# Filler matmuls on the tensor engine at the first tile, the last tile and the tail of the attention and FFN block

A Trainium2 kernel in raw Bass, reviewed for correctness before it was run.

## The reference

~~~python
import numpy as np
import jax
import jax.numpy as jnp
def _softmax(x, axis=-1):
    return jax.nn.softmax(x, axis=axis)
def _gelu(x):
    return jax.nn.gelu(x, approximate=True)
def _silu(x):
    return jax.nn.silu(x)
def _sigmoid(x):
    return jax.nn.sigmoid(x)
def _layernorm(x, axis=-1, eps=1e-05):
    m = jnp.mean(x, axis=axis, keepdims=True)
    v = jnp.var(x, axis=axis, keepdims=True)
    return (x - m) / jnp.sqrt(v + eps)
def _scatter_add(tgt, idx, src, axis=0):
    return tgt.at[idx].add(src)
def _segment_sum(src, seg, n):
    return jax.ops.segment_sum(src, seg, n)
kernel_name = 'mk_audio_tower_d1_tok_audfeat2048_r4_64c16b'
def setup_inputs(seed: int=0):
    np.random.seed(seed)
    _w = jnp.asarray
    def _rec_inputs():
        import jax
        import jax.numpy as jnp
        _rk = jax.random.key(seed)
        x = 0.000106427 + 1.00001 * jax.random.normal(jax.random.fold_in(_rk, 1), (64, 96, 512), jnp.float32)
        return x
    x = _rec_inputs()
    def _L0_tok_setup():
        import jax, jax.numpy as jnp
        import numpy as np
        key = jax.random.key(seed)
        N, C, T = (64, 128, 512)
        qkv = jax.random.normal(key, (N, 3 * C, T), dtype=jnp.float32)
        return {'qkv': qkv}
    _L0_tok_all = _L0_tok_setup()
    _L0_tok_in = {k: v for k, v in _L0_tok_all.items() if k in ()}
    del _L0_tok_all
    def _L0_attn_setup():
        import jax, jax.numpy as jnp
        import numpy as np
        HEADS, KV_HEADS, HEAD_DIM = (16, 4, 128)
        WINDOW, ROPE_THETA, EPS = (128, 10000.0, 1e-06)
        def _rms_norm(x, w):
            xf = x.astype(jnp.float32)
            y = xf * jax.lax.rsqrt(jnp.mean(xf * xf, axis=-1, keepdims=True) + EPS)
            return (y * (1.0 + w.astype(jnp.float32))).astype(x.dtype)
        def _rope_cos_sin(T, dtype):
            inv_freq = 1.0 / ROPE_THETA ** (jnp.arange(0, HEAD_DIM, 2, dtype=jnp.float32) / HEAD_DIM)
            pos = jnp.arange(T, dtype=jnp.float32)
            freqs = pos[:, None] * inv_freq[None, :]
            emb = jnp.concatenate([freqs, freqs], axis=-1)
            return (emb.astype(dtype), emb)
        def _rotate_half(x):
            x1, x2 = jnp.split(x, 2, axis=-1)
            return jnp.concatenate([-x2, x1], axis=-1)
        key = jax.random.key(seed)
        ks = jax.random.split(key, 7)
        B, T, D = (2, 512, 512)
        s = lambda k, shape, fan: jax.random.normal(k, shape, jnp.float32) * fan ** (-0.5)
        return {'x': jax.random.normal(ks[0], (B, T, D), jnp.float32), 'Wq': s(ks[1], (HEADS * HEAD_DIM, D), D), 'Wk': s(ks[2], (KV_HEADS * HEAD_DIM, D), D), 'Wv': s(ks[3], (KV_HEADS * HEAD_DIM, D), D), 'Wo': s(ks[4], (D, HEADS * HEAD_DIM), HEADS * HEAD_DIM), 'qn_w': jax.random.normal(ks[5], (HEAD_DIM,), jnp.float32) * 0.02, 'kn_w': jax.random.normal(ks[6], (HEAD_DIM,), jnp.float32) * 0.02}
    _L0_attn_all = _L0_attn_setup()
    _L0_attn_in = {k: v for k, v in _L0_attn_all.items() if k in ('Wq', 'Wk', 'Wv', 'Wo', 'qn_w', 'kn_w')}
    del _L0_attn_all
    def _L0_ffn_setup():
        import jax, jax.numpy as jnp
        import numpy as np
        EPS = 1e-08
        def _quantize(w):
            gamma = jnp.mean(jnp.abs(w))
            return jnp.clip(jnp.round(w / (gamma + EPS)), -1.0, 1.0)
        def _bitlinear(x, w):
            return jnp.matmul(x, _quantize(w).T)
        key = jax.random.key(seed)
        k1, k2, k3, k4 = jax.random.split(key, 4)
        d, h = (512, 1408)
        x = jax.random.normal(k1, (4, 512, d), dtype=jnp.float32)
        w1 = jax.random.normal(k2, (h, d), dtype=jnp.float32)
        w2 = jax.random.normal(k3, (h, d), dtype=jnp.float32)
        w3 = jax.random.normal(k4, (d, h), dtype=jnp.float32)
        return {'x': x, 'w1': w1, 'w2': w2, 'w3': w3}
    _L0_ffn_all = _L0_ffn_setup()
    _L0_ffn_in = {k: v for k, v in _L0_ffn_all.items() if k in ('w1', 'w2', 'w3')}
    del _L0_ffn_all
    return {'x': x, 'L0_attn_Wq': _L0_attn_in['Wq'], 'L0_attn_Wk': _L0_attn_in['Wk'], 'L0_attn_Wv': _L0_attn_in['Wv'], 'L0_attn_Wo': _L0_attn_in['Wo'], 'L0_attn_qn_w': _L0_attn_in['qn_w'], 'L0_attn_kn_w': _L0_attn_in['kn_w'], 'L0_ffn_w1': _L0_ffn_in['w1'], 'L0_ffn_w2': _L0_ffn_in['w2'], 'L0_ffn_w3': _L0_ffn_in['w3']}
def reference(x, L0_attn_Wq, L0_attn_Wk, L0_attn_Wv, L0_attn_Wo, L0_attn_qn_w, L0_attn_kn_w, L0_ffn_w1, L0_ffn_w2, L0_ffn_w3):
    import jax
    import jax.numpy as jnp
    def _L0_tok_ref(qkv):
        import jax, jax.numpy as jnp
        import numpy as np
        ch = qkv.shape[1] // 3
        q, k, v = jnp.split(qkv, 3, axis=1)
        scale = 1.0 / np.sqrt(np.sqrt(ch)).astype(np.float32)
        weight = jnp.einsum('bct,bcs->bts', q * scale, k * scale)
        weight = jax.nn.softmax(weight.astype(jnp.float32), axis=-1).astype(weight.dtype)
        return jnp.einsum('bts,bcs->bct', weight, v)
    def _L0_attn_ref(x, Wq, Wk, Wv, Wo, qn_w, kn_w):
        import jax, jax.numpy as jnp
        import numpy as np
        HEADS, KV_HEADS, HEAD_DIM = (16, 4, 128)
        WINDOW, ROPE_THETA, EPS = (128, 10000.0, 1e-06)
        def _rms_norm(x, w):
            xf = x.astype(jnp.float32)
            y = xf * jax.lax.rsqrt(jnp.mean(xf * xf, axis=-1, keepdims=True) + EPS)
            return (y * (1.0 + w.astype(jnp.float32))).astype(x.dtype)
        def _rope_cos_sin(T, dtype):
            inv_freq = 1.0 / ROPE_THETA ** (jnp.arange(0, HEAD_DIM, 2, dtype=jnp.float32) / HEAD_DIM)
            pos = jnp.arange(T, dtype=jnp.float32)
            freqs = pos[:, None] * inv_freq[None, :]
            emb = jnp.concatenate([freqs, freqs], axis=-1)
            return (emb.astype(dtype), emb)
        def _rotate_half(x):
            x1, x2 = jnp.split(x, 2, axis=-1)
            return jnp.concatenate([-x2, x1], axis=-1)
        B, T, D = x.shape
        H, Hkv, Dh = (HEADS, KV_HEADS, HEAD_DIM)
        G = H // Hkv
        q = (x @ Wq.T).reshape(B, T, H, Dh).transpose(0, 2, 1, 3)
        k = (x @ Wk.T).reshape(B, T, Hkv, Dh).transpose(0, 2, 1, 3)
        v = (x @ Wv.T).reshape(B, T, Hkv, Dh).transpose(0, 2, 1, 3)
        q = _rms_norm(q, qn_w)
        k = _rms_norm(k, kn_w)
        emb_c, emb_f = _rope_cos_sin(T, x.dtype)
        cos = jnp.cos(emb_f).astype(x.dtype)[None, None]
        sin = jnp.sin(emb_f).astype(x.dtype)[None, None]
        q = q * cos + _rotate_half(q) * sin
        k = k * cos + _rotate_half(k) * sin
        q = q * Dh ** (-0.5)
        qg = q.reshape(B, Hkv, G, T, Dh)
        scores = jnp.einsum('bhgtd,bhkd->bhgtk', qg.astype(jnp.float32), k.astype(jnp.float32))
        dist = jnp.arange(T)[:, None] - jnp.arange(T)[None, :]
        mask = (dist >= 0) & (dist <= WINDOW)
        scores = jnp.where(mask[None, None, None], scores, jnp.finfo(jnp.float32).min)
        att = jax.nn.softmax(scores, axis=-1).astype(x.dtype)
        ctx = jnp.einsum('bhgtk,bhkd->bhgtd', att, v)
        out = ctx.reshape(B, H, T, Dh).transpose(0, 2, 1, 3).reshape(B, T, H * Dh)
        return out @ Wo.T
    def _L0_ffn_ref(x, w1, w2, w3):
        import jax, jax.numpy as jnp
        import numpy as np
        EPS = 1e-08
        def _quantize(w):
            gamma = jnp.mean(jnp.abs(w))
            return jnp.clip(jnp.round(w / (gamma + EPS)), -1.0, 1.0)
        def _bitlinear(x, w):
            return jnp.matmul(x, _quantize(w).T)
        x1 = _bitlinear(x, w1)
        x2 = _bitlinear(x, w2)
        hidden = jax.nn.sigmoid(x1) * x2
        return _bitlinear(hidden, w3)
    h = _L0_tok_ref(x)
    h = h + _L0_attn_ref(_layernorm(h, axis=-1), L0_attn_Wq, L0_attn_Wk, L0_attn_Wv, L0_attn_Wo, L0_attn_qn_w, L0_attn_kn_w)
    h = h + _L0_ffn_ref(_layernorm(h, axis=-1), L0_ffn_w1, L0_ffn_w2, L0_ffn_w3)
    return h
_drawn_inputs = setup_inputs
def setup_inputs(seed=0):
    import zlib
    import numpy as np
    out = dict(_drawn_inputs(seed))
    spreads = {}
    factors = {}
    for name, (base, spread) in spreads.items():
        noise = np.random.default_rng([zlib.crc32(name.encode()), seed]).standard_normal(out[name].shape)
        drawn = base * np.exp(spread * noise) if base else spread * noise
        out[name] = jnp.asarray(drawn.astype(out[name].dtype))
    for name, factor in factors.items():
        out[name] = (out[name] * factor).astype(out[name].dtype)
    return out
~~~

## The kernel before

This version passed the check below.

Parts that the change does not touch are left out, as marked.

~~~python
import numpy as np
import concourse.bass as bass
from concourse import mybir
from contextlib import ExitStack
FP32 = mybir.dt.float32
F32R = mybir.dt.float32r
F16 = mybir.dt.float16
I32 = mybir.dt.int32
ALU = mybir.AluOpType
ACT = mybir.ActivationFunctionType
AX = mybir.AxisListType
MAX_OP = bass.bass_isa.ReduceOp.max
ADD_OP = bass.bass_isa.ReduceOp.add
B, CH, T = 64, 32, 512
P = 128
GB = P // CH
NG = B // GB
NT = T // P
STEPS = GB * NT
DMA = 16
START = 1
TOK_SCALE = float(np.float32(1.0 / np.sqrt(np.sqrt(32.0)))) ** 2
D = 512
KD = D // P
HEADS, KV, HD = 16, 4, 128
FF = 1408
Q_AT, K_AT, V_AT, O_AT = 0, KD * HEADS * HD, KD * (HEADS + KV) * HD, KD * (HEADS + 2 * KV) * HD
ATTN_W = O_AT + HEADS * D
FFN_W = 3 * KD * FF
ATTN_PARTS = ((Q_AT, K_AT), (K_AT, V_AT), (V_AT, O_AT), (O_AT, ATTN_W))
A_CHUNK, F_CHUNK = 1024, FF
A_CHUNKS, F_CHUNKS = ATTN_W // A_CHUNK, FFN_W // F_CHUNK
LN_EPS, RMS_EPS, GAMMA_EPS = 1e-5, 1e-6, 1e-8
X_SCALE = 2.0 ** 11
class Weights:
    def __init__(self, sb):
        self.attn = sb("attn_slots", [P, (A_CHUNKS + 1) * A_CHUNK])
        self.ffn = sb("ffn_w", [P, FFN_W], F16)
        self.scale = sb("w_scale", [P, 4])
        self.eps_q, self.eps_k = sb("eps_q", [P, 1]), sb("eps_k", [P, 1])
        self.o_unscale = sb("o_unscale", [P, 1])
        self.halves = self.attn[:, :].bitcast(F16)
    def raw(self, c):
        return self.attn[:, (c + 1) * A_CHUNK:(c + 2) * A_CHUNK]
    def half(self, at, n, low):
        c, off = divmod(at, A_CHUNK)
        start = (2 * c + low) * A_CHUNK + off
        return self.halves[:, start:start + n]
    def hi(self, at, n):
        return self.half(at, n, 0)
    def lo(self, at, n):
# ... lines 52 to 54 left out
LOOK, MAXIMA_AT, PICK_ROW = 6, 2, 9
# ... lines 56 to 64 left out
def token_attention(nc, qk, vt, h1, ident_in, W, w_attn, w_ffn):
    with ExitStack() as ctx:
        def sb(name, shape, dt=FP32):
            return ctx.enter_context(nc.sbuf_tensor(name, shape, dt))
        def pb(name):
            return ctx.enter_context(nc.psum_tensor(name, [P, T], FP32))
        def sem(name):
            return ctx.enter_context(nc.semaphore(name))
        NB, NV, NE, NS = 3, 2, 3 * GB, 3
        QP = [sb(f"q_parts{n}", [P, GB, T], F32R) for n in range(NB)]
        KP = [sb(f"k_parts{n}", [P, GB, T], F32R) for n in range(NB)]
        VT = [sb(f"v_t{n}", [P, NT, P]) for n in range(NV)]
        raw = sb("qk_raw", [P, 2, T])
        high, low = sb("qk_high", [P, 2, T], F32R), sb("qk_low", [P, 2, T], F32R)
        E = sb("exps", [P, NE, T])
# ... lines 80 to 94 left out
        S = [pb(f"score_rows{n}") for n in range(NS)]
        ST = [pb(f"score_cols{n}") for n in range(3)]
        OUT = pb("tok_out")
        DEN = pb("tok_den")
        NA = 8
# ... lines 100 to 116 left out
        COPIES = 6 * DMA
        MAX_AT = 2 + STEPS - LOOK
        TAKE = 1
        PICK_AT, SPREAD_AT = 4, 5
        VALUES_AT = [7, 9, 10, 11, 13, 15, 16, 17]
        SPLIT_AT = 14
        EARLY = 14
        MEASURE_AT, CONVERT_AT = [12, 16], [11, 16]
        MEASURED = 6
        SCALED = 14
        A_MEASURED = [range(4 * g, 4 * g + 4) if g < A_CHUNKS // 4 else () for g in range(NG)]
        F_MEASURED = [range(2 * g, 2 * g + 2) if g < MEASURED else () for g in range(NG)]
        A_CONVERTED = [range(2 * (g - MEASURED), 2 * (g - MEASURED) + 2) if g >= MEASURED else () for g in range(NG)]
        F_CONVERTED = [()] * MEASURED + [(0,), (1,), (2,), (3,), (4,), (5,), (6, 7), (8, 9), (10,), (11,)]
# ... lines 131 to 206 left out
        def _(pool):
# ... lines 208 to 214 left out
            def attn_low(c):
                pool.wait_ge(a_hi, c + 1)
                nc.gpsimd.tensor_tensor(W.lo(c * A_CHUNK, A_CHUNK), W.raw(c), W.hi(c * A_CHUNK, A_CHUNK), ALU.subtract
                                        ).then_inc(a_lo, 1)
            def reduce_partitions():
# ... lines 220 to 238 left out
        def _(act):
# ... lines 240 to 254 left out
            def attn_high(c):
                act.wait_ge(a_scaled, c + 1)
                if c > 0:
                    act.wait_ge(a_lo, c)
                nc.scalar.copy(W.hi(c * A_CHUNK, A_CHUNK), W.raw(c)).then_inc(a_hi, 1)
            for g in range(3):
                split_high(g)
# ... lines 262 to 281 left out
        def _(dve):
# ... lines 283 to 311 left out
            def largest(c):
                dve.wait_ge(a_in[c % NA], DMA * (c // NA + 1))
                nc.vector.tensor_reduce(amax[:, c:c + 1], W.raw(c), AX.X, ALU.max, apply_absolute_value=True
                                        ).then_inc(a_stat, 1)
            def below(c):
# ... lines 317 to 323 left out
            def scales():
                dve.wait_ge(a_stat, A_CHUNKS)
                dve.wait_ge(f_stat, F_CHUNKS)
                for m, (lo, hi) in enumerate(ATTN_PARTS):
                    nc.vector.tensor_reduce(amax4[:, m:m + 1], amax[:, lo // A_CHUNK:hi // A_CHUNK], AX.X, ALU.max
                                            ).then_inc(folded, 1)
                for m in range(3):
# ... lines 331 to 347 left out
                link(nc.vector.tensor_scalar(W.o_unscale[:, :], tmp[:, 0:1], 2.0 ** -15, None, ALU.mult))
                for m, (lo, hi) in enumerate(ATTN_PARTS):
                    n = (hi - lo) // A_CHUNK
                    last = nc.vector.tensor_copy(scale_of[:, lo // A_CHUNK:hi // A_CHUNK],
                                                 W.scale[:, m:m + 1].to_broadcast([P, n]))
                link(last)
                link(nc.vector.tensor_scalar(tmp[:, 0:3], fsum_all[:, :], 1.0 / (FF * D), GAMMA_EPS, ALU.mult, ALU.add))
                for m in range(3):
                    of = slice(m * KD, (m + 1) * KD)
                    mean = tmp[:, m:m + 1].to_broadcast([P, KD])
                    link(nc.vector.tensor_scalar(thr_of[:, of], mean, 0.5, None, ALU.mult))
                    last = nc.vector.tensor_scalar(nthr_of[:, of], mean, -0.5, None, ALU.mult)
                link(last)
            def weights(g, k):
                if k in (1, 5, 9, 13) and A_MEASURED[g]:
# ... lines 363 to 378 left out
            for g in range(NG):
# ... lines 380 to 385 left out
                for k in range(EARLY):
# ... lines 387 to 393 left out
                    if k == PICK_ROW:
                        finish(g)
        @block.tensor
        def _(pe):
            def enter_ring(n):
# ... lines 399 to 401 left out
            def rows(g, k):
                b, t = k // NT, k % NT
                if k == 0:
                    pe.wait_ge(stacked, COPIES * (g + 1))
                bank = enter_ring(ring["row", g, k])
                nc.tensor.matmul(bank[:, :], QP[g % NB][0:3 * CH, b, t * P:(t + 1) * P], KP[g % NB][0:3 * CH, b, :],
                                 start=True, stop=True).then_inc(s_full, 1)
            def transpose_maxima(g):
                pe.wait_ge(max_split, 2 * (g + 1))
                bank = enter_ring(ring["max", g])
                nc.tensor.matmul(bank[0:2 * STEPS, 0:P], max_parts[:, :, :].bitcast(FP32), ident[:, :],
                                 start=True, stop=True).then_inc(s_full, 1)
            def pick(g):
                pe.wait_ge(sums_out, 2 * g + 1)
                bank = enter_ring(ring["pick", g])
                first = ident[:, :].rearrange("p (b c) -> p b c", c=CH)[:, :, 0]
                for i in range(NT):
                    last = nc.tensor.matmul(bank[:, i * GB:(i + 1) * GB], den[:, i * P:(i + 1) * P], first,
                                            start=True, stop=True)
                last.then_inc(s_full, 1)
            def cols(g, u):
                n = STEPS * g + u
# ... lines 424 to 426 left out
                if n >= 3:
                    pe.wait_ge(exp_done, n - 2)
                nc.tensor.matmul(ST[n % 3][:, :], KP[g % NB][0:3 * CH + 2, b, i * P:(i + 1) * P],
                                 QP[g % NB][0:3 * CH + 2, b, :], start=True, stop=True).then_inc(st_done, 1)
            def values(g, i, sums):
                if i == 0 and sums and g > 0:
                    pe.wait_ge(h_done, g)
                if i == 0 and not sums:
                    if g > 0:
                        pe.wait_ge(sums_out, 2 * g)
                    pe.wait_ge(v_in[g % NV], DMA * (g // NV + 1))
                pe.wait_ge(exp_done, STEPS * g + GB * (i + 1))
                for b in range(GB):
                    into, by = (DEN, ones[:, :]) if sums else (OUT, VT[g % NV][:, i, b * CH:(b + 1) * CH])
                    last = nc.tensor.matmul(into[b * CH:(b + 1) * CH, :], by, E[:, (STEPS * g + GB * i + b) % NE, :],
                                            start=(i == 0), stop=(i == NT - 1))
                if sums:
                    last.then_inc(pv_done, 1)
            def spread_inverses(g):
                pe.wait_ge(s_free, ring["pick", g] + 1)
                for i in range(NT):
                    for b in range(GB):
                        last = nc.tensor.matmul(DEN[b * CH:(b + 1) * CH, i * P:(i + 1) * P],
                                                rden[:, i, b:b + 1].to_broadcast([P, CH]), ident[:, :],
                                                start=True, stop=True)
                last.then_inc(spread, 1)
            def step(g, u):
                if u < MAX_AT and g + 1 < NG:
# ... lines 455 to 483 left out
TOK = 64 * 32
NTT = TOK // P
SEQ = 32
BT = P // SEQ
G = HEADS // KV
KF = FF // P
V_SHIFT = 2.0 ** -16
def blocks(nc, W, h1, tables_in, norm_in, mask_in, ident_in, out):
    with ExitStack() as ctx:
        def sb(name, shape, dt=FP32):
            return ctx.enter_context(nc.sbuf_tensor(name, shape, dt))
        def sem(name):
            return ctx.enter_context(nc.semaphore(name))
        PROJ = [ctx.enter_context(nc.psum_tensor(f"proj{n}", [P, D], FP32)) for n in range(2)]
        TR = [ctx.enter_context(nc.psum_tensor(f"transposed{n}", [P, D], FP32)) for n in range(2)]
        FB = [ctx.enter_context(nc.psum_tensor(f"ffn_sum{n}", [P, D], FP32)) for n in range(BT)]
        SCORES, DOWN = TR[1], TR[0]
# ... lines 501 to 513 left out
        xhr, xlr = sb("x_hi_rows", [P, D], F16), sb("x_lo_rows", [P, D], F16)
        xh, xl = sb("x_hi", [P, KD, P], F16), sb("x_lo", [P, KD, P], F16)
        sq = [sb(f"squares{n}", [P, D]) for n in range(2)]
        ss = sb("sums_sq", [P, KV + HEADS])
        ms = sb("mean_sq", [P, KV + HEADS])
        rr = sb("rms_inv", [P, KV + HEADS])
        ra = [sb(f"rope_cos{n}", [P, D]) for n in range(2)]
        rb = [sb(f"rope_sin{n}", [P, D]) for n in range(2)]
        rope = sb("roped", [P, 1 + KV, D])
        kT = sb("k_t", [P, KV, P])
        qT = sb("q_t", [P, KV, G * P])
        v = sb("v", [P, KV * HD])
        sm = sb("scores", [P, HEADS, SEQ])
        sd = sb("scores_less_max", [P, HEADS, SEQ])
        pr = sb("probs", [P, HEADS, SEQ])
        mx = sb("row_maxima", [P, HEADS])
        den = sb("row_sums", [P, HEADS])
        rden = sb("row_sums_inv", [P, HEADS])
        pT = sb("probs_t", [P, KV, G * SEQ])
        ch, cl = sb("ctx_hi", [P, HEADS, P], F16), sb("ctx_lo", [P, HEADS, P], F16)
        h2 = sb("h2", [P, D])
        x2n = sb("x2n", [P, D])
        x2hr, x2lr = sb("x2_hi_rows", [P, D], F16), sb("x2_lo_rows", [P, D], F16)
        x2h, x2l = sb("x2_hi", [P, KD, P], F16), sb("x2_lo", [P, KD, P], F16)
        th = sb("tanh", [P, D])
        hid = sb("hidden", [P, D])
        hh, hl = sb("hidden_hi", [P, KF, P], F16), sb("hidden_lo", [P, KF, P], F16)
        o_tile = sb("out_tile", [P, D])
        const_in, const_set = sem("b_const_in"), sem("b_const_set")
        ln_in, res_in, out_done = sem("b_ln_in"), sem("b_res_in"), sem("b_out_done")
        ln1_var, ln1_rstd, ln1 = sem("b_ln1_var"), sem("b_ln1_rstd"), sem("b_ln1")
        ln2_var, ln2_rstd, ln2 = sem("b_ln2_var"), sem("b_ln2_rstd"), sem("b_ln2")
        x_turned, x_hi, x_lo = sem("b_x_turned"), sem("b_x_hi"), sem("b_x_lo")
        proj, squared, ssum, roped_a, roped_b = (sem("b_proj"), sem("b_squared"), sem("b_ssum"), sem("b_roped_a"),
                                                 sem("b_roped_b"))
        added, mean_sq, rms, q_ready, v_out = (sem("b_added"), sem("b_mean_sq"), sem("b_rms"), sem("b_q_ready"),
                                               sem("b_v_out"))
        qkt, qkt_out = sem("b_qkt"), sem("b_qkt_out")
        scored, masked, sub, exped, probs = (sem("b_scored"), sem("b_masked"), sem("b_sub"), sem("b_exped"),
                                             sem("b_probs"))
        soft = sem("b_soft")
        ln1_self, ln2_self = sem("b_ln1_self"), sem("b_ln2_self")
        taken, pt_out, pv, c_hi, c_lo = sem("b_taken"), sem("b_pt_out"), sem("b_pv"), sem("b_c_hi"), sem("b_c_lo")
        o_sum, h2_done = sem("b_o_sum"), sem("b_h2_done")
        x2_turned, x2_hi, x2_lo = sem("b_x2_turned"), sem("b_x2_hi"), sem("b_x2_lo")
        f1, tanhed, gated, hid_hi, hid_lo = (sem("b_f1"), sem("b_tanhed"), sem("b_gated"), sem("b_hid_hi"),
                                             sem("b_hid_lo"))
        w3, o_out = sem("b_w3"), sem("b_o_out")
        NPROJ = 2 + KV
        FG = [range(0, 4), range(4, 8), range(8, KF)]
        NF = len(FG)
        TRANSPOSE_AT = {(0, 0): [0, 1], (0, 1): [2, 3], (1, 0): [4]}
        SCORES_AT = (1, 1)
        BANK = (PROJ[0], FB[2], FB[3], PROJ[0], PROJ[1], TR[1])
        DOWN_FIRST = 4
        block = ctx.enter_context(nc.Block())
        def over_tiles(eng, body):
            body(0, True, False)
            with eng.Fori(1, NTT - 1) as n:
                body(n, True, True)
            body(NTT - 1, True, True)
            body(NTT, False, True)
        def bcast(ap, shape, at):
            return ap.unsqueeze(at).to_broadcast(shape)
        def context(tile, b):
            return tile[:, :, b * SEQ:(b + 1) * SEQ]
        def weighed(b):
            return FB[b][:, :].rearrange("p (u t) -> p u t", t=SEQ)
        @block.sync
        def _(sp):
            sp.dma_start(h_ln[:, :], h1[0:P, :]).then_inc(ln_in, DMA)
            for dst, src in ((tables[:, :, :], tables_in), (norm_w[:, :, :], norm_in), (mask[:, :], mask_in),
                             (ident[:, :], ident_in)):
                sp.dma_start(dst, src).then_inc(const_in, DMA)
            def turn_x(n):
                sp.wait_ge(x_hi, n + 1)
                sp.dma_start(xh[:, :, :], xhr[:, :], transpose=True).then_inc(x_turned, DMA)
                sp.wait_ge(x_lo, n + 1)
                sp.dma_start(xl[:, :, :], xlr[:, :], transpose=True).then_inc(x_turned, DMA)
            def turn_x2(n):
                sp.wait_ge(x2_hi, n + 1)
                sp.dma_start(x2h[:, :, :], x2hr[:, :], transpose=True).then_inc(x2_turned, DMA)
                sp.wait_ge(x2_lo, n + 1)
                sp.dma_start(x2l[:, :, :], x2lr[:, :], transpose=True).then_inc(x2_turned, DMA)
            turn_x(0)
            def body(n, attn, ffn):
                more = attn and not (isinstance(n, int) and n + 1 >= NTT)
                if more:
                    sp.wait_ge(ln1, n + 1)
                    sp.dma_start(h_ln[:, :], h1[bass.ds((n + 1) * P, P), :]).then_inc(ln_in, DMA)
                if attn:
                    sp.wait_ge(h2_done, n)
                    sp.dma_start(h_res[:, :], h1[bass.ds(n * P, P), :]).then_inc(res_in, DMA)
                if ffn:
                    turn_x2(n - 1)
                if more:
                    turn_x(n + 1)
                if ffn:
                    sp.wait_ge(o_out, n + START)
                    sp.dma_start(out[bass.ds((n - 1) * P, P), :], o_tile[:, :]).then_inc(out_done, DMA)
            for n in range(NTT + 1):
                body(n, n < NTT, n > 0)
            sp.wait_ge(out_done, DMA * NTT + START)
        @block.gpsimd
        def _(pool):
            def inv_std(n, m, var_done, out_sem):
                pool.wait_ge(var_done, n + 1)
                nc.gpsimd.tensor_tensor(rstd[:, m, :], var[:, m, :], minus_half[:, 0:1], ALU.pow).then_inc(out_sem, 1)
            def rope_sum(n, c):
                pool.wait_ge(roped_b, 5 * n + c + 1)
                nc.gpsimd.tensor_tensor(rope[:, c, :], ra[c % 2][:, :], rb[c % 2][:, :], ALU.add).then_inc(added, 1)
# ... lines 625 to 637 left out
            rope_sum(0, 0)
            def body(n, attn, ffn):
                if not attn:
                    return
                for c in range(1, 1 + KV):
                    rope_sum(n, c)
                if not (isinstance(n, int) and n + 1 >= NTT):
                    inv_std(n + 1, 0, ln1_var, ln1_rstd)
                    x_low(n + 1)
# ... lines 647 to 650 left out
        def _(act):
# ... lines 652 to 654 left out
            def square(n, c):
                act.wait_ge(proj, NPROJ * n + c + 1)
                if not (isinstance(n, int) and 5 * n + c < 2):
                    act.wait_ge(ssum, 5 * n + c - 1)
                nc.scalar.activation(sq[c % 2][:, :], BANK[c][:, :], ACT.Square).then_inc(squared, 1)
            def tanh(n, f):
                w = len(FG[f]) * P
                act.wait_ge(f1, 2 * NF * n + 2 * f + 1)
                act.wait_ge(gated, NF * n + f + START)
                nc.scalar.activation(th[:, 0:w], FB[2 * (f % 2)][:, 0:w], ACT.Tanh, scale=0.5 / X_SCALE
                                     ).then_inc(tanhed, 1)
            def hidden_hi(n, f):
# ... lines 667 to 670 left out
            def take_qk(n, c):
                act.wait_ge(qkt, 5 * n + c + 1)
                src = TR[c % 2][:, :]
                if c == 0:
                    nc.scalar.copy(kT[:, :, :].rearrange("p h t -> p (h t)"), src).then_inc(qkt_out, 1)
# ... lines 676 to 679 left out
            square(0, 0)
            def body(n, attn, ffn):
                last = isinstance(n, int) and n + 1 >= NTT
                if attn:
                    square(n, 1)
                if ffn:
                    act.wait_ge(ln2, n)
                    nc.scalar.copy(x2hr[:, :], x2n[:, :]).then_inc(x2_hi, 1)
                if attn:
                    for c in range(2, KV + 1):
                        square(n, c)
                    act.wait_ge(proj, NPROJ * (n + 1))
                    nc.scalar.mul(v[:, :], BANK[NPROJ - 1][:, :], V_SHIFT).then_inc(v_out, 1)
                for f in range(NF):
                    for m in range(2):
                        if ffn and m == 0:
                            tanh(n - 1, f)
                        if attn:
                            for c in TRANSPOSE_AT.get((f, m), []):
                                take_qk(n, c)
                        if attn and (f, m) == (NF - 1, 1):
                            act.wait_ge(sub, n + 1)
                            nc.scalar.activation(pr[:, :, :], sd[:, :, :], ACT.Exp).then_inc(exped, 1)
                        if attn and not last and (f, m) == (1, 0):
                            take_x(n + 1)
                        if ffn and m == 1:
                            hidden_hi(n - 1, f)
                if attn:
                    act.wait_ge(pv, n + 1)
                    for b in range(BT):
                        nc.scalar.copy(context(ch, b), weighed(b)).then_inc(c_hi, 1)
                    if not last:
                        square(n + 1, 0)
            over_tiles(act, body)
        @block.vector
        def _(dve):
# ... lines 716 to 730 left out
            def rotate(n, c):
                dve.wait_ge(squared, 5 * n + c + 1)
                if not (isinstance(n, int) and 5 * n + c < 2):
                    dve.wait_ge(added, 5 * n + c - 1)
                w = 2 if c == 0 else 0
# ... lines 736 to 755 left out
            def gate(n, f):
                w = len(FG[f]) * P
                dve.wait_ge(tanhed, NF * n + f + 1)
                dve.wait_ge(f1, 2 * NF * n + 2 * f + 2)
                nc.vector.scalar_tensor_tensor(hid[:, 0:w], th[:, 0:w], 1.0, FB[2 * (f % 2) + 1][:, 0:w],
                                               ALU.add, ALU.mult).then_inc(gated, 1)
            def hidden_lo(n, f):
# ... lines 763 to 779 left out
            rotate(0, 0)
            def body(n, attn, ffn):
                last = isinstance(n, int) and n + 1 >= NTT
                if attn:
                    rotate(n, 1)
                if ffn:
                    ln_apply(n - 1, 1, h2[:, :], x2n[:, :], ln2_rstd, ln2)
                if ffn:
                    dve.wait_ge(x2_hi, n)
                    nc.vector.tensor_tensor(x2lr[:, :], x2n[:, :], x2hr[:, :], ALU.subtract).then_inc(x2_lo, 1)
                if attn:
                    for c in range(2, KV + 1):
                        rotate(n, c)
                    if not last:
                        dve.wait_ge(ln_in, DMA * (n + 2))
                        ln_stats(n + 1, 0, h_ln[:, :], ln1_var, ln1_self)
                if ffn:
                    gate(n - 1, 0)
                    hidden_lo(n - 1, 0)
                if attn and not last:
                    ln_apply(n + 1, 0, h_ln[:, :], xn[:, :], ln1_rstd, ln1)
                if ffn:
                    gate(n - 1, 1)
                step = [0]
                def link(ins):
                    step[0] += 1
                    ins.then_inc(soft, 1)
                    dve.wait_ge(soft, 5 * n + step[0])
                if attn:
                    dve.wait_ge(scored, n + 1)
                    nc.vector.transpose(sm[:, :, :].rearrange("p u k -> p (u k)"), SCORES[:, :]).then_inc(taken, 1)
                if ffn:
                    hidden_lo(n - 1, 1)
                if attn:
                    dve.wait_ge(taken, n + 1)
                    link(nc.vector.tensor_tensor(sm[:, :, :], sm[:, :, :], bcast(mask[:, :], [P, HEADS, SEQ], 1), ALU.add))
# ... lines 816 to 818 left out
                if ffn:
                    gate(n - 1, 2)
                if attn:
                    dve.wait_ge(exped, n + 1)
                    link(nc.vector.tensor_reduce(den[:, :], pr[:, :, :], AX.X, ALU.add))
# ... lines 824 to 829 left out
                if ffn:
                    hidden_lo(n - 1, 2)
                if attn:
                    for b in range(BT):
                        context_lo(n, b)
                if ffn:
                    dve.wait_ge(w3, n)
                    dve.wait_ge(out_done, DMA * (n - 1) + START)
                    nc.vector.scalar_tensor_tensor(o_tile[:, :], DOWN[:, :], 2.0 ** -6, h2[:, :], ALU.mult, ALU.add
                                                   ).then_inc(o_out, 1)
                if attn:
                    if not last:
                        rotate(n + 1, 0)
                    dve.wait_ge(o_sum, n + 1)
# ... lines 844 to 850 left out
            over_tiles(dve, body)
        @block.tensor
        def _(pe):
            pe.wait_ge(const_in, 4 * DMA)
            def transpose(dst, src, last_sem):
                for k in range(KD):
                    t = nc.tensor.transpose(dst[:, k * P:(k + 1) * P], src[:, k * P:(k + 1) * P], ident[:, :])
                t.then_inc(last_sem, 1)
            def split_products(dst, pairs, done):
                for i, (ah, al, bh, bl) in enumerate(pairs):
                    nc.tensor.matmul(dst, ah, bh, start=(i == 0), stop=False)
                    nc.tensor.matmul(dst, ah, bl, start=False, stop=False)
                    t = nc.tensor.matmul(dst, al, bh, start=False, stop=(i == len(pairs) - 1))
                t.then_inc(done, 1)
            def project(n, c):
                if c == 0:
                    pe.wait_ge(x_turned, 2 * DMA * (n + 1))
                first = isinstance(n, int) and n == 0
                if c == 0 and not first:
                    pe.wait_ge(squared, 5 * n - 1)
                    pe.wait_ge(roped_b, 5 * n - 1)
                if c == 3:
                    pe.wait_ge(squared, 5 * n + 1)
                    pe.wait_ge(roped_b, 5 * n + 1)
                if c in (1, 2) and not first:
                    pe.wait_ge(c_lo, BT * n)
                if c == 4 and not first:
                    pe.wait_ge(h2_done, n)
                if c == NPROJ - 1 and not first:
                    pe.wait_ge(taken, n)
                pairs = []
                for k in range(KD):
                    at = (K_AT + k * KV * HD if c == 0 else V_AT + k * KV * HD if c == NPROJ - 1
                          else Q_AT + k * HEADS * HD + (c - 1) * D)
                    pairs.append((xh[:, k, :], xl[:, k, :], W.hi(at, D), W.lo(at, D)))
                split_products(BANK[c][:, :], pairs, proj)
            def gate_products(n, f, m):
# ... lines 888 to 893 left out
                for j, t in enumerate(FG[f]):
                    for k in range(KD):
                        at = (m * KD + k) * FF + t * P
                        w = ffn_w[:, at:at + P]
                        dst = FB[2 * (f % 2) + m][:, j * P:(j + 1) * P]
                        nc.tensor.matmul(dst, w, x2h[:, k, :], start=(k == 0), stop=False)
                        ins = nc.tensor.matmul(dst, w, x2l[:, k, :], start=False, stop=(k == KD - 1))
                ins.then_inc(f1, 1)
            def transpose_qk(n, c, ffn):
# ... lines 903 to 905 left out
                if c == 1:
                    pe.wait_ge(v_out, n + 1)
                if c >= 2:
                    pe.wait_ge(qkt_out, 5 * n + c - 1)
                transpose(TR[c % 2], rope[:, c, :], qkt)
            def scores(n):
                pe.wait_ge(qkt_out, 5 * n + 5)
                for h in range(KV):
                    for b in range(BT):
                        ins = nc.tensor.matmul(SCORES[b * SEQ:(b + 1) * SEQ, h * P:(h + 1) * P],
                                               kT[:, h, b * SEQ:(b + 1) * SEQ], qT[:, h, b * P:(b + 1) * P],
                                               start=True, stop=True)
                ins.then_inc(scored, 1)
            def down_products(n, tiles):
                if tiles[0] == 0:
                    if isinstance(n, int) and n + 1 >= NTT:
                        pe.wait_ge(o_out, n + START)
                    else:
                        pe.wait_ge(qkt_out, 5 * (n + 1) + 5)
                for k in tiles:
                    if k == 0 or k in (FG[1][0], FG[2][0]):
                        f = [g[0] for g in FG].index(k)
                        pe.wait_ge(hid_hi, NF * n + f + 1)
                        pe.wait_ge(hid_lo, NF * n + f + 1)
                    at = 2 * KD * FF + k * D
                    nc.tensor.matmul(DOWN[:, :], hh[:, k, :], ffn_w[:, at:at + D], start=(k == 0), stop=False)
                    ins = nc.tensor.matmul(DOWN[:, :], hl[:, k, :], ffn_w[:, at:at + D], start=False,
                                           stop=(k == KF - 1))
                if tiles[-1] == KF - 1:
                    ins.then_inc(w3, 1)
            def weigh_values(n, ffn):
                pe.wait_ge(v_out, n + 1)
                pe.wait_ge(pt_out, n + 1)
                if ffn:
                    pe.wait_ge(gated, NF * n + START)
                for h in range(KV):
                    for b in range(BT):
                        of = slice(b * SEQ, (b + 1) * SEQ)
                        ins = nc.tensor.matmul(FB[b][:, h * P:(h + 1) * P], v[of, h * HD:(h + 1) * HD], pT[of, h, :],
                                               start=True, stop=True)
                ins.then_inc(pv, 1)
            def output_products(n):
                pe.wait_ge(squared, 5 * n + 5)
                pe.wait_ge(roped_b, 5 * n + 5)
                for k in range(HEADS):
                    if k == 0:
                        pe.wait_ge(c_hi, BT * (n + 1))
                        pe.wait_ge(c_lo, BT * (n + 1))
                    at = O_AT + k * D
                    ah, al = ch[:, k, :], cl[:, k, :]
                    bh, bl = W.hi(at, D), W.lo(at, D)
                    nc.tensor.matmul(PROJ[1][:, :], ah, bh, start=(k == 0), stop=False)
                    nc.tensor.matmul(PROJ[1][:, :], ah, bl, start=False, stop=False)
                    ins = nc.tensor.matmul(PROJ[1][:, :], al, bh, start=False, stop=(k == HEADS - 1))
                ins.then_inc(o_sum, 1)
            project(0, 0)
            def body(n, attn, ffn):
                last = isinstance(n, int) and n + 1 >= NTT
                if attn:
                    for c in range(1, NPROJ):
                        project(n, c)
                for f in range(NF):
                    for m in range(2):
                        if ffn:
                            gate_products(n - 1, f, m)
                        if attn:
                            for c in TRANSPOSE_AT.get((f, m), []):
                                transpose_qk(n, c, ffn)
                            if (f, m) == SCORES_AT:
                                scores(n)
                if ffn:
                    down_products(n - 1, range(0, DOWN_FIRST))
                if attn and not last:
                    project(n + 1, 0)
                if attn:
                    weigh_values(n, ffn)
                if ffn:
                    down_products(n - 1, range(DOWN_FIRST, KF))
                if attn:
                    output_products(n)
            over_tiles(pe, body)
def program(nc, qk, vt, w_attn, w_ffn, tables, norm_w, mask, ident, out):
    h1 = nc.dram_tensor("h1_rows", (TOK, D), FP32, kind="Internal").ap()
    with ExitStack() as ctx:
        W = Weights(lambda name, shape, dt=FP32: ctx.enter_context(nc.sbuf_tensor(name, shape, dt)))
        token_attention(nc, qk, vt, h1, ident, W, w_attn, w_ffn)
        blocks(nc, W, h1, tables, norm_w, mask, ident, out)
_OUTS = [((B, CH, T), "float32")]
def _constants():
    inv_freq = (1.0 / np.float32(10000.0) ** (np.arange(0, HD, 2, dtype=np.float32) / HD)).astype(np.float32)
    freqs = np.arange(SEQ, dtype=np.float32)[:, None] * inv_freq[None, :]
    emb = np.concatenate([freqs, freqs], axis=-1)
    cos, sin = np.cos(emb).astype(np.float32), np.sin(emb).astype(np.float32)
    sin[:, :HD // 2] *= -1.0
    rotary = np.tile(np.stack([cos, sin, cos, sin], axis=1), (BT, 1, 1))
    t = np.arange(P)[:, None] % SEQ
    mask = np.where(np.arange(SEQ)[None, :] <= t, 0.0, -1e30).astype(np.float32)
    return rotary.astype(np.float32), mask, np.eye(P, dtype=np.float32)
def _tiled(w):
    return w.reshape(-1, P, w.shape[1]).transpose(1, 0, 2).reshape(P, -1)
def kernel(**inputs):
    import concourse.bacc as _bacc
    from concourse.bass_utils import run_bass_kernel_spmd as _run
    a = {k: np.asarray(v) for k, v in inputs.items()}
    rotary, mask, ident = _constants()
    v = a["x"][:, 2 * CH:].reshape(NG, GB, CH, NT, P)
    qk = a["x"][:, :2 * CH].reshape(NG, GB, 2, CH, T)
    qn, kn = a["L0_attn_qn_w"], a["L0_attn_kn_w"]
    halves = [np.concatenate([w[HD // 2:], w[:HD // 2]]) for w in (qn, kn)]
    arrays = {
        "qk": qk.transpose(0, 3, 1, 2, 4).reshape(NG, P, 2, T),
        "v_t": v.transpose(0, 4, 3, 1, 2).reshape(NG, P, T),
        "w_attn": np.concatenate([_tiled(a[f"L0_attn_{n}"].T) for n in ("Wq", "Wk", "Wv", "Wo")], axis=1),
        "w_ffn": np.concatenate([_tiled(a[f"L0_ffn_{n}"].T) for n in ("w1", "w2", "w3")], axis=1),
        "rotary": rotary,
        "norm_weights": np.broadcast_to(np.stack([qn, halves[0], kn, halves[1]]), (P, 4, HD)),
        "causal": mask,
        "identity": ident,
    }
    arrays = {k: np.ascontiguousarray(v) for k, v in arrays.items()}
    nc = _bacc.Bacc("TRN2", target_bir_lowering=False, num_devices=1, dynamic_dma_scratch_size=1024)
    args = [nc.dram_tensor(f"in_{k}", v.shape, mybir.dt.from_np(v.dtype), kind="ExternalInput").ap()
            for k, v in arrays.items()]
    out = nc.dram_tensor("out", _OUTS[0][0], FP32, kind="ExternalOutput").ap()
    program(nc, *args, out.rearrange("b c t -> (b c) t"))
    r = _run(nc, [{f"in_{k}": v for k, v in arrays.items()}], core_ids=[0])
    return r.results[0]["out"]
~~~

## The change

The tensor engine stalls during the prologue, around tile 0, in the last tile and at the start of the FFN-only tail, and its clock gate may fall back to half rate there. The change adds `keep_busy(bank, count)`, which issues throwaway fp16 matmuls on resident weights into a PSUM bank not in use at that point. The counts (10, `WAITS`, 8, 12, 9, 32) are sized to each stall, and the steady loop is left unchanged. Every filler result is later overwritten or never read.

~~~diff
--- before.py
+++ after.py
@@ -565,8 +565,9 @@
         TRANSPOSE_AT = {(0, 0): [0, 1], (0, 1): [2, 3], (1, 0): [4]}
         SCORES_AT = (1, 1)
         BANK = (PROJ[0], FB[2], FB[3], PROJ[0], PROJ[1], TR[1])
         DOWN_FIRST = 4
+        WAITS = {2: 4, 3: 11, 4: 2}
         block = ctx.enter_context(nc.Block())
         def over_tiles(eng, body):
             body(0, True, False)
             with eng.Fori(1, NTT - 1) as n:
@@ -957,29 +958,44 @@
                     nc.tensor.matmul(PROJ[1][:, :], ah, bh, start=(k == 0), stop=False)
                     nc.tensor.matmul(PROJ[1][:, :], ah, bl, start=False, stop=False)
                     ins = nc.tensor.matmul(PROJ[1][:, :], al, bh, start=False, stop=(k == HEADS - 1))
                 ins.then_inc(o_sum, 1)
+            def keep_busy(bank, count):
+                for _ in range(count):
+                    nc.tensor.matmul(bank[:, :], W.hi(K_AT, P), W.hi(Q_AT, D), start=True, stop=True)
+            keep_busy(FB[0], 10)
             project(0, 0)
             def body(n, attn, ffn):
+                first = isinstance(n, int) and n == 0
                 last = isinstance(n, int) and n + 1 >= NTT
                 if attn:
                     for c in range(1, NPROJ):
                         project(n, c)
+                if not attn:
+                    keep_busy(FB[2], 32)
                 for f in range(NF):
                     for m in range(2):
                         if ffn:
                             gate_products(n - 1, f, m)
                         if attn:
                             for c in TRANSPOSE_AT.get((f, m), []):
+                                if first and c >= 2:
+                                    keep_busy(FB[0], WAITS[c])
                                 transpose_qk(n, c, ffn)
                             if (f, m) == SCORES_AT:
                                 scores(n)
                 if ffn:
                     down_products(n - 1, range(0, DOWN_FIRST))
+                if first:
+                    keep_busy(FB[0], 8)
                 if attn and not last:
                     project(n + 1, 0)
+                if last and attn:
+                    keep_busy(TR[1], 9)
                 if attn:
                     weigh_values(n, ffn)
+                if first:
+                    keep_busy(TR[0], 12)
                 if ffn:
                     down_products(n - 1, range(DOWN_FIRST, KF))
                 if attn:
                     output_products(n)
~~~

## The check

The check is the build for the chip, then a run in the instruction-level simulator with its race detector on. The run must end, and the outputs must be finite and agree with the reference within bounds. The ways it can end:

A. it passes
B. a data race: two accesses to the same memory (SBUF, PSUM or DRAM) that nothing orders, a PSUM bank conflict among them
C. a semaphore race: a wait that different increments can meet, or an increment or clear that is not ordered with a wait and can change what the wait sees
D. deadlock or hang: instructions wait on each other for ever, whether the build finds the cycle, the simulator stops, or the run times out
E. NaN or inf turns up in an output or on the way
F. wrong values: finite, but they differ from the reference by more than the check allows
G. a read of memory that was never written or still holds another tile's data, or an access out of bounds
H. the build refuses the kernel: no space, an operand or instruction that the hardware rules do not allow, or a check of the builder such as low-precision accumulation
I. the chip stops the program with an error

## The review, before the run

`keep_busy` adds no wait and no increment, so no semaphore count changes. Each call is legal only if every reader of its bank is already ordered before the tensor engine reaches it. That was checked bank by bank.

**Operands.** `W.hi(K_AT, P)` is chunk 8, offset 0, and `W.hi(Q_AT, D)` is chunk 0, offset 0. Both were converted in `token_attention` and are only read here. Shapes are [128,128] by [128,512] fp16 into one 2 KiB bank, which is legal. Products of scaled fp16 weights over 128 rows stay finite in fp32. The call before `project(0, 0)` no longer sits behind `x_turned`, so it relies on the boundary between the two `Block`s. The unguarded `sp.dma_start(h_ln...)` into reused SBUF already relies on that boundary.

**FB[0] at tile 0** (10, then 4, 11 and 2 from `WAITS`, then 8). In `body(0, True, False)` no gate products run. FB[0] is first needed by `weigh_values(0)`, later on the same engine, with `start=True` over all 512 columns. ACT and DVE read it only after `pv`. Safe.

**TR[0] at tile 0** (12). The last writer is the transpose for c = 4. Its reader is `take_qk(0, 4)`, and `scores(0)` already waited `qkt_out >= 5`. No DOWN group is open because `ffn` is false. Safe.

**FB[2] in the tail** (32). Tile 15's context reads were closed by `output_products(15)`, which waits `c_hi` and `c_lo` at 64. The next use is `gate_products(15, 1, 0)` on the same engine. Safe.

**Accumulation groups.** In tile 15 the DOWN group is open in TR[0] across the filler, but the filler's `start=True` goes to TR[1], another bank. Safe.

**TR[1] in the last tile** (9). This is the place that deserves the least trust. TR[1] is also `SCORES`. In `body(15, True, True)` the tensor engine runs `scores(15)` at (1,1), then `gate_products(14, 2, 0)` and `(14, 2, 1)`, then `down_products(14, range(0, 4))`. Since `last` skips `project(16, 0)`, `keep_busy(TR[1], 9)` comes next.

The reader of `SCORES` is DVE: `nc.vector.transpose(sm..., SCORES[:, :]).then_inc(taken, 1)`. The filler therefore needs `taken >= 16`. The newest value the tensor engine has waited for is 15, in `project(15, 5)`. The waits after `scores(15)` are:

- `down_products(14, …)` takes the else branch, since 14 + 1 < 16. It waits `qkt_out >= 80`, the same ACT wait that `scores(15)` already made.
- At k = 0 it waits `hid_hi >= 43` and `hid_lo >= 43`, both for f = 0. On DVE, `hidden_lo(14, 0)` stands before `gate(14, 1)` and therefore before the transpose.
- The waits of `gate_products` are not shown. For f = 2 they need to protect FB[0] and FB[1] from the f = 0 readers. Even a wait on gate f = 1 precedes the transpose on DVE. Gate f = 2 cannot be awaited there, because it consumes these very products.

The waits that do imply the transpose, `pt_out >= 16` and `gated` in `weigh_values(15)`, come after the filler. Nothing orders the nine full-bank writes with DVE's read of `SCORES`.

In time, 48 narrow and 8 wide matmuls separate them, so the transpose would usually finish first and values may look right. A detector that works from ordering still sees a tensor write against a vector read of one bank. By the Trainium skill's page on PSUM, such a collision on the chip raises an error and corrupts the read. PROJ[0] was provably free at that point, since its c = 3 contents had been consumed before that transpose.

**Deadlock.** There are no new waits, so none is added.

Chances: A 0.11, B 0.83, C 0.01, D 0.01, E 0.005, F 0.02, G 0.005, H 0.005, I 0.005.

Forecast: B

## The result

The version failed with a data race.

~~~text
PsumBankConflict: PSUM bank conflict (core 0): PE WRITE(transposed1) and the earlier DVE READ(transposed1) both use PSUM bank 3, partitions 0-31, and nothing orders them: the earlier instruction is DVE instruction #1249 and engine PE is only synchronized with DVE instructions through #1247. Two engines may not access one 2048-byte PSUM bank within the same 32-partition quadrant at the same time, reads included and whether or not their bytes overlap (here partitions 0-127 on DVE and 0-127 on PE): the bank is one single-ported RAM per partition and the hardware does not arbitrate. On trn2 the NEFF runs to completion and NRT reports TRAINIUM_NC_ERROR_TYPE_PSUM_COLLISION (NRT_EXEC_COMPLETED_WITH_ERR, code 1004), a colliding read can return corrupted data and a colliding Activation or DVE write is mostly dropped; measured for every pairing of a PE write, an Activation read or write and a DVE read or write in one block, clean across quadrants and across banks. Order the two with a semaphore wait, or put them on different banks. (neuron-cc's scheduler fences such pairs, in a pass concourse does not run; Tile serializes the accesses to each PSUM bank.)
Prior Instruction I-5273 : DVE StreamTranspose wait:S[b_scored]>=16 out=[dt.float32@scores_set:[[512, 128], [1, 512]]] in=[dt.float32@transposed1_set:[[512, 128], [1, 512]]]  update:S[b_taken]++1
Current Instruction I-6364 :  PE Matmult out=[dt.float32@transposed1_set:[[512, 128], [1, 512]]] in=[dt.float16@attn_slots_set:[[43008, 128], [1, 512]], dt.float16@attn_slots_set+16384:[[43008, 128], [1, 128]]] start_tensor_calc=True stop_tensor_calc=True tile_size=(128, 128) tile_position=(0, 0) 
~~~

## The repair

A later version passed the same check. Against the failing version:

~~~diff
--- before.py
+++ after.py
@@ -984,19 +984,19 @@
                             if (f, m) == SCORES_AT:
                                 scores(n)
                 if ffn:
                     down_products(n - 1, range(0, DOWN_FIRST))
                 if first:
                     keep_busy(FB[0], 8)
                 if attn and not last:
                     project(n + 1, 0)
                 if last and attn:
-                    keep_busy(TR[1], 9)
+                    keep_busy(PROJ[0], 9)
                 if attn:
                     weigh_values(n, ffn)
                 if first:
                     keep_busy(TR[0], 12)
                 if ffn:
                     down_products(n - 1, range(DOWN_FIRST, KF))
                 if attn:
                     output_products(n)
             over_tiles(pe, body)
~~~

## Why

The faulty call is `keep_busy(TR[1], 9)` under `if last and attn:`. `TR[1]` is the PSUM tensor `transposed1`, and `SCORES, DOWN = TR[1], TR[0]` makes it the bank of attention scores too.

The tool message fits that call and no other. The write goes to `transposed1`. Its operands are 512 columns at offset 0 and 128 columns at offset 16384 of `attn_slots`. Those are `W.hi(Q_AT, D)` and `W.hi(K_AT, P)`: chunk 8, and 2 × 8 × 1024 = 16384. Only `keep_busy` pairs them, and only this call passes `TR[1]`.

The earlier read is `nc.vector.transpose(sm..., SCORES[:, :])`, which waits `b_scored >= 16`. `scores` increments that semaphore once per tile and DVE waits `scored, n + 1`, so the read belongs to tile 15. With NTT = 2048 / 128 = 16, that is the last tile.

The order on the tensor engine in `body(15, True, True)` is:

- `project(15, 5)` waits `taken >= 15`, which covers the transposes of tiles 0 to 14.
- `scores(15)` fills the bank.
- The remaining gate products follow, then `down_products(14, range(0, 4))`. That call waits `hid_hi` and `hid_lo` at 3 × 14 + 0 + 1 = 43.
- The filler writes the whole bank.

On DVE, `hidden_lo(14, 0)` stands first, then `gate(14, 1)`, then the transpose. A wait that covers `hidden_lo(14, 0)` therefore stops short of the transpose. The message says the same: the read is DVE instruction #1249, and the tensor engine is synchronized only through #1247.

The waits that would have covered the transpose, `pt_out >= 16` and `gated >= 46` in `weigh_values(15)`, stand after the filler. Before the change this gap did no harm. After `scores(15)` the tensor engine never wrote `TR[1]` again, so no release wait was needed there.

The repair changes one line, to `keep_busy(PROJ[0], 9)`. The last data in `PROJ[0]` is projection c = 3 of tile 15, since `BANK` gives that bank to c = 0 and c = 3 and `project(16, 0)` is skipped.

The usual guard for reusing that bank, the `squared` and `roped_b` waits in `project(n + 1, 0)`, is skipped with it. Other waits do the work. On ACT, `square(15, 3)` stands before `hidden_hi(14, 0)`. On DVE, `rotate(15, 3)` stands before `hidden_lo(14, 0)`. The two waits at 43 in `down_products` come before the filler, so both readers are covered. This argument takes the increments in the omitted bodies of `hidden_hi` and `hidden_lo` from the semaphore names; the passing run agrees with it.

Nothing reads `PROJ[0]` afterwards: `output_products` uses `PROJ[1]`, and the FFN tail has no projection. So the repair is a cure. The conflicting write is gone from the bank that still has a pending reader.

The other `keep_busy` calls, on `FB[0]`, `FB[2]` and `TR[0]`, have nothing to do with the fault. The repair leaves them alone and that version passed.

A wait `taken >= 16` before the original filler should also order the pair, at the price of stalling the engine the filler is meant to keep busy (not run).

The message does not say which of the nine filler matmuls was caught. No run shows whether the values came out wrong, or whether any version keeps the clock up.

## On a chip

Yes, if the filler overlaps the DVE transpose: the Trainium skill's page on PSUM says that a matmul write against a VectorE read of one bank and quadrant raises `PSUM_COLLISION` (status 1004) and can corrupt the read, which here would damage tile 15's scores, and the tool message says the same. A filler write that lands before the read would replace the scores outright; that follows from the code. Whether the two meet on a given chip run depends on timing that nothing shown measures.

## The review in hindsight

The review was right. The deciding step was to ask what value of `taken` the filler needs, 16, and to go through the waits the tensor engine makes before the filler, reasoning about those of `gate_products` that are not shown. It found 15 in `project(15, 5)` and 43 on `hid_hi` and `hid_lo`, and saw that on DVE `hidden_lo(14, 0)` comes before the transpose. The message's "only synchronized with DVE instructions through #1247" matches that gap. It also kept apart "would usually finish first" and "is ordered".

One step is thin. It calls `PROJ[0]` "provably free at that point, since its c = 3 contents had been consumed before that transpose". Order on DVE relative to a transpose that the tensor engine has not waited for proves nothing about the tensor engine. A wait that does close it is the one on `hid_hi` and `hid_lo` at 43, which stands behind `square(15, 3)` and `rotate(15, 3)`. The review had quoted that wait a few lines earlier but did not apply it here. The conclusion held, and the repair uses that bank.

## What to carry to other kernels

Throwaway matmuls are full PSUM writes: before giving them a bank, find its last read or write on every other engine and, earlier in the tensor engine's code, a wait whose value covers that very trip, or a `Block` boundary between the two. Check first and last trips separately, because work skipped there takes its waits along, and a bank that was never written again may have had no release wait at all. Check every name a bank goes by, as with `TR[1]` and `SCORES` here. Where a filler's bank has a reader still pending, moving the filler to a bank whose readers are already covered can remove the race without adding a wait, as it did here. Check also that the new bank holds no open accumulation group and no data still to be read: at this point `TR[0]`, which is `DOWN`, held an open group that a filler with `start=True` would have destroyed.
